# A change to a kernel

A Trainium2 kernel in raw Bass. Each change is traced through the code before it is run; then its result is given, and at the end why.

## The inputs

The reference program's inputs, by name, type and shape:

~~~text
x: float32 [16, 64, 64, 96]
L0_conv_W1: float32 [384, 96]
L0_conv_b1: float32 [384]
L0_conv_W2: float32 [96, 384]
L0_conv_b2: float32 [96]
L0_conv_coef: float32 [384, 3]
L1_conv_W_in: float32 [384, 96]
L1_conv_conv_w: float32 [192, 3]
L1_conv_conv_b: float32 [192]
L1_conv_W_x: float32 [38, 192]
L1_conv_W_dt: float32 [192, 6]
L1_conv_b_dt: float32 [192]
L1_conv_A_log: float32 [192, 16]
L1_conv_D: float32 [192]
L1_conv_W_out: float32 [96, 192]
~~~

## The kernel

This version passes the check below. Parts that the changes do not touch are left out, as marked.

~~~python
from contextlib import ExitStack
import numpy as np
import concourse.bass as bass
from concourse import mybir
F32 = mybir.dt.float32
BF16 = mybir.dt.bfloat16
ALU = mybir.AluOpType
ACT = mybir.ActivationFunctionType
NS, HH, WW, C = 16, 64, 64, 96
L = HH * WW
GROUP = 3
HID = 384
NF = HID // 128
GW, GH = 100, 98
NB = GW // 4
BC = 4 * GH
DI, DSTATE, RANK = 192, 16, 6
T = 512
NC8 = L // T
NJ, NQ = DI // 32, DSTATE // 4
NU = NJ * NQ
NG = NU // 3
NHC, NAV, NHS = 6, 8, 6
XB_H = 8
LEAD = 2
RING = 3
BATCH = 8
OUT_AT = 20
AT = {
    "pe": dict(pb=1, red=5),
    "act": dict(xn=8, y=(18, 6), d=13, mid=23, batch=16),
    "dve": dict(),
    "pool": dict(u=23, bc=(17, 20), y=(18, 9)),
    "sp": dict(rd=(1, 2, 3, 4), ru=(7, 9, 11, 13), cs=(15, 16, 17, 18), dl=20, du=3, x1=19, out=23),
}
LAG = {"pe": 0, "act": 4, "dve": 2, "pool": 1, "sp": 1}
UNRINGED = ("SLD", "WLD", "DLD", "WARM")
BATCHED = ("X", "Z", "DBC", "DT")
def s_steps():
    out = []
    for b in range(HH // XB_H):
        out += [("ST", b), ("SA", b), ("SB", b)]
    return out
def w_steps():
    out = []
    for b in range(NB + 3):
        if b < NB:
            out.append(("W_up", b))
        if 1 <= b <= NB:
            out += [("W_f", b - 1, f) for f in range(NF)]
        if b >= 3 and (b % 2 == 0 or b == NB + 2):
            out.append(("W_dn", (b - 3) // 2))
        if 2 <= b <= NB + 1:
            out.append(("W_2", b - 2))
    return out
def d_steps():
    return [(h, k) for k in range(NC8) for h in ("D_lo", "D_hi")]
W_HEAD = 72
S_LAST, W_FIRST, W_LAST, D_FIRST, D_LAST = 86, 106, 91, 101, 136
X_AT, Z_AT, DBC_AT, DT_AT = (10, 7), (11, 11), 15, 18
KEEP_FREE = tuple(range(9, 11))
PE_US = {"ST": 0.45, "SA": 0.70, "SB": 0.70, "W_up": 0.70, "W_f": 0.71, "W_2": 2.10, "W_dn": 0.75, "D_lo": 1.20, "D_hi": 1.20,
         "X": 2.72, "Z": 0.92, "DBC": 1.82, "DT": 0.50, "OUT": 2.70, "WARM": 0.215}
PE_PB, PE_RED = 0.22, 1.00
WARM_TO = 4.8
OFFSET = {"S": 2, "D": 1}
def even(steps, lo, hi):
    free = [p for p in range(lo, hi + 1) if p % NU not in KEEP_FREE]
    return [(free[i * len(free) // len(steps)], st) for i, st in enumerate(steps)]
def loads(lo, hi, rows):
    load = {}
    for p in range(lo, hi + 1):
        load[p] = PE_PB * (p % 3 == AT["pe"]["pb"]) + PE_RED * ((p - AT["pe"]["red"]) % 3 == 0)
    for p, st in rows:
        if lo <= p <= hi:
            load[p] += PE_US.get(st[0], 0.2)
    return load
def level(steps, lo, hi, rows):
    load = loads(lo, hi, rows)
    groups = {}
    for p in range(lo, hi + 1):
        groups.setdefault((p - 1) // 3, []).append(p)
    for limit in range(300, 1200, 5):
        out, todo = [], list(steps)
        for slots in groups.values():
            room = limit / 100 * len(slots) / 3 - sum(load[p] for p in slots)
            share = room / len(slots)
            for i, p in enumerate(slots):
                while (todo and p % NU not in KEEP_FREE and room >= PE_US[todo[0][0]] / 2
                       and room > share * (len(slots) - 1 - i)):
                    room -= PE_US[todo[0][0]]
                    out.append((p, todo.pop(0)))
        if not todo:
            return out
    raise ValueError("the steps find no place")
def warm(rows):
    load = loads(0, NC8 * NU - 1, rows)
    out = []
    for p in range(3, NC8 * NU, 3):
        short = WARM_TO - load[p] - load[p - 1] - load[p - 2]
        out += [(p, ("WARM", p, i)) for i in range(int(short / PE_US["WARM"]))]
    return out
def mamba_rows(k, z_only=False):
    at = k * NU
    rows = [(at + Z_AT[t], ("Z", k, t)) for t in range(2)]
    if not z_only:
        rows += [(at + X_AT[t], ("X", k, t)) for t in range(2)] + [(at + DBC_AT, ("DBC", k))]
        rows += [(at + DT_AT, ("DT", k, t)) for t in range(2)]
    return rows
def stage_rows(s, w_head, w_tail, d, beside=()):
    rows, w = [], w_steps()
    if s:
        rows += [(0, ("SLD", 0))] + even(s_steps(), 3, S_LAST) + [(S_LAST + 5, ("SG1", 0)), (S_LAST + 10, ("SG2", 0))]
    if d:
        rows += [(D_FIRST - 6, ("DLD", 0)), (D_FIRST - 2, ("DG", 0))] + even(d_steps(), D_FIRST, D_LAST)
        rows += [(D_LAST + 5, ("DG1", 0)), (D_LAST + 10, ("DG2", 0))]
    if w_tail:
        rows += level(w[W_HEAD:], 0, W_LAST, rows + list(beside))
    if w_head:
        rows += [(S_LAST + 4, ("WLD", 0)), (W_FIRST - 3, ("WG", 0))] + even(w[:2], W_FIRST - 8, W_FIRST - 6)
        rows += level(w[2:W_HEAD], W_FIRST, NC8 * NU - 1, rows + list(beside))
    return rows
def padded(rows):
    rows = sorted(rows, key=lambda r: r[0])
    n = sum(st[0] not in UNRINGED for _, st in rows)
    return rows + [(rows[-1][0], ("PAD", i)) for i in range(-n % RING)]
def plan_of(kind):
    rows = []
    for k in range(NC8):
        if kind != "last" or k < NC8 - LEAD:
            rows += mamba_rows(k)
        elif k == NC8 - LEAD:
            rows += mamba_rows(k, True)
        rows.append((k * NU + OUT_AT, ("PAD", -1) if kind == "first" and k == 0 else ("OUT", k)))
    if kind == "last":
        rows.append((NC8 * NU + OUT_AT, ("OUT", NC8)))
        return padded(rows)
    rows = stage_rows(kind != "tail", kind != "tail", True, True, rows) + rows
    return padded(rows + (warm(rows) if kind != "tail" else []))
def plan_before():
    rows = [r for r in stage_rows(False, True, False, False) if r[0] > 140]
    for k in (NC8 - 2, NC8 - 1):
        rows += [r for r in mamba_rows(k) if not (k == NC8 - 2 and r[1][0] == "Z")]
    return padded(rows)
def head_before():
    return [st for p, st in stage_rows(True, True, False, False) if 90 <= p <= 140]
def alone(*streams):
    rows = []
    for steps in streams:
        rows += [(i / len(steps), st) for i, st in enumerate(steps)]
    return padded(rows)
def build(nc, A):
    ctx = ExitStack()
    with ctx:
        def sb(name, shape, dt=F32):
            return ctx.enter_context(nc.sbuf_tensor(name, shape, dt))
        def ps(name, shape):
            return ctx.enter_context(nc.psum_tensor(name, shape, F32))
        def sem(name):
            return ctx.enter_context(nc.semaphore(name))
        t1_d = nc.dram_tensor("t1_scratch", [NS, GW, HH * C], F32, kind="Internal").ap()
        v2_d = nc.dram_tensor("v2_scratch", [NS, HH, GW, C], F32, kind="Internal").ap()
        xt_d = nc.dram_tensor("xt_scratch", [NS, C, L], F32, kind="Internal").ap()
        x1_d = nc.dram_tensor("x1_scratch", [NS, C, L], F32, kind="Internal").ap()
        dl_d = nc.dram_tensor("delta_scratch", [2, DI, T], F32, kind="Internal").ap()
        du_d = nc.dram_tensor("deltax_scratch", [2, DI, T], F32, kind="Internal").ap()
        dc_d = nc.dram_tensor("c_scratch", [2, DSTATE, T], F32, kind="Internal").ap()
# ... lines 168 to 170 left out
        dn_w = sb("dn_w", [GW, 96])
# ... lines 172 to 192 left out
        xb = sb("xb", [128, 2, 4, C])
# ... lines 194 to 199 left out
        rr = sb("rr", [GW, 2, 4, C])
# ... lines 201 to 214 left out
        gnd = sb("gnd", [C, 2])
# ... lines 216 to 246 left out
        py = ps("py", [128, 512])
        ld_w = sem("ld_w")
        sp_passed = sem("sp_passed")
        zset = sem("zset")
        setup_v = sem("setup_v")
        setup_a = sem("setup_a")
        pe_conv = sem("pe_conv")
        cb_free = [sem(f"cb_free{i}") for i in range(RING)]
        xb_ld = [sem("xb_ld0"), sem("xb_ld1")]
        t1_st = sem("t1_st")
        t1_ld = [sem("t1_ld0"), sem("t1_ld1")]
        v2_st = [sem("v2_st0"), sem("v2_st1")]
        rr_ld = [sem("rr_ld0"), sem("rr_ld1")]
        xs_bn = sem("xs_bn")
        x1_bn = sem("x1_bn")
        dve_m = [sem("dve_ms"), sem("dve_md")]
        act_dd = sem("act_dd")
        act_v = [sem("act_vs"), sem("act_vd")]
        xt_st = sem("xt_st")
        xt_ld = [sem("xt_ld0"), sem("xt_ld1")]
        x1_st = [sem("x1_st0"), sem("x1_st1")]
        act_w = sem("act_w")
        pool_w = sem("pool_w")
        pool_s = sem("pool_s")
        pool_d = sem("pool_d")
# ... lines 272 to 290 left out
        pool_hc = sem("pool_hc")
        pe_red = sem("pe_red")
        act_y = sem("act_y")
        act_d = sem("act_d")
        pool_y = sem("pool_y")
        pool_g = sem("pool_g")
        out_st = sem("out_st")
        xtok = A["x"].rearrange("s h w c -> s (h w) c")
        otok = A["out"].rearrange("s h w c -> s (h w) c")
        def tok(ap, s, t0_, n):
            v = ap[bass.ds(s, 1), t0_:t0_ + n, :].rearrange("o t c -> (o t) c")
            return v.rearrange("(i p) c -> p i c", p=128)
        loads = [
            (up_w[:, :, :], A["up_w"]), (up_h[:, :], A["up_h"]), (dn_h[:, :], A["dn_h"]),
            (dn_w[:, :], A["dn_w"]), (ident[:, :], A["ident"]), (gavg[:, :], A["gavg"]),
            (w1t[:, :], A["W1T"]), (w2t[:, :, :], A["W2T"].rearrange("(f p) c -> p f c", p=128)),
            (g2[:, 0, :, 0:C], A["W1"].rearrange("(f p) c -> p f c", p=128)),
            (b1t[:, :], A["b1"]),
            (coef[:, :, :], A["coef"].rearrange("(f p) k -> p f k", p=128)),
# ... lines 310 to 319 left out
            (wdt[32:32 + RANK, :], A["WdtT"]), (wdt[96:96 + RANK, :], A["WdtT"]),
            (wx[:, :, 0:RANK + 2 * DSTATE], A["WxT"].rearrange("(t p) e -> p t e", p=C)),
            (wx[:, :, 96:96 + RANK], A["WxT"][:, 2 * DSTATE:2 * DSTATE + RANK].rearrange("(t p) e -> p t e", p=C)),
        ]
        N_FREE = len(loads) - 2
        HEAD = w_steps()[:W_HEAD] + [("WLD", 0), ("WG", 0)]
        SETUP_STEPS = 3
        N_SETUP = 12
        BEFORE = [alone([("SLD", 0)] + s_steps() + [("SG1", 0), ("SG2", 0)]),
                  alone([("WLD", 0), ("WG", 0)] + w_steps(), [("SLD", 0)] + s_steps()),
                  alone([("DLD", 0), ("DG", 0)] + d_steps() + [("DG1", 0), ("DG2", 0)], head_before()), plan_before()]
        FIRST, FULL, TAIL, LAST = [plan_of(kind) for kind in ("first", "full", "tail", "last")]
        LOOPS = NS - 2
        def ringed(plan):
            return sum(st[0] not in UNRINGED for _, st in plan)
        UF = ringed(FULL)
        starts = [SETUP_STEPS]
        for plan in BEFORE:
            starts.append(starts[-1] + ringed(plan))
        base_full = starts[-1]
        base_tail = base_full + LOOPS * UF
        assert ringed(FIRST) == UF and UF % RING == 0 and all(v % RING == 0 for v in starts)
        class Steps:
            def __init__(self, plan, base, thirds, s, prev=None, whole_w=False):
                self.plan, self.base, self.thirds, self.s, self.prev = plan, base, thirds, s, prev
                self.whole_w = whole_w
                self.at = {st: i for i, st in enumerate(st for _, st in plan if st[0] not in UNRINGED)}
            def find(self, st, user):
                if st in self.at and (st not in HEAD or user in HEAD or self.whole_w):
                    return self.at[st]
                before = {p: i for i, p in enumerate(p for _, p in self.prev if p[0] not in UNRINGED)}
                return before[st] - len(before)
            def sample(self, st):
                if st[0][0] == "W":
                    return self.s + (2 if st in HEAD and not self.whole_w else 1)
                return self.s + OFFSET[st[0][0]]
            def done(self, i):
                return count(pe_conv, self.base + i + 1)
            def freed(self, i):
                return count(cb_free[i % RING], self.thirds + (i // RING + 1))
            def freed_all(self, steps):
                last = [max([i for i in steps if i % RING == p], default=None) for p in range(RING)]
                return [(cb_free[p], self.freed(i)) for p, i in enumerate(last) if i is not None]
        def run(when, unit_fn, step_fn, a_fn, c_fn):
            def iteration(st, chunks, units, last=False):
                todo = list(st.plan)
                for k in chunks:
# ... lines 367 to 374 left out
                for _, step in todo:
                    step_fn(st, step)
            for plan, base, s, whole_w in zip(BEFORE[:3], starts, (-2, -1, -1), (False, True, False)):
                st = Steps(plan, base, base // RING, s, None, whole_w)
                for _, step in plan:
                    step_fn(st, step)
            iteration(Steps(BEFORE[3], starts[3], starts[3] // RING, -1, BEFORE[2]), (NC8 - 2, NC8 - 1), False)
            iteration(Steps(FIRST, base_full, base_full // RING, 0, BEFORE[3]), range(NC8), True)
            for s in range(1, LOOPS):
# ... lines 384 to 388 left out
        def count(sm, v):
            return max(v, 0)
        def ahead(s, k):
            return (s, k + LEAD) if k + LEAD < NC8 else (s + 1, k + LEAD - NC8)
        block = ctx.enter_context(nc.Block())
        @block.sync
        def _(sp):
            for dst, src in loads[:N_FREE]:
                sp.dma_start(dst, src).then_inc(ld_w, 16)
            sp.wait_ge(zset, count(zset, 3))
            sp.sem_inc(sp_passed, 1)
            for dst, src in loads[N_FREE:]:
                sp.dma_start(dst, src).then_inc(ld_w, 16)
            def load_xb(x, b):
                sp.dma_start(xb[:, b % 2], tok(xtok, x, b * T, T)).then_inc(xb_ld[b % 2], 16)
            def load_t1(w, m):
                src = t1_d[bass.ds(w, 1)].rearrange("o w f -> (o w f)").rearrange(
                    "(i p c) -> p i c", p=128, c=C)[:, 5 * m:5 * m + 5, :]
                sp.dma_start(t1r[:, m % 2], src).then_inc(t1_ld[m % 2], 16)
            def load_rr(d, m):
                src = v2_d[bass.ds(d, 1), 4 * m:4 * m + 4].rearrange("o h w c -> (o h) w c").rearrange(
                    "h w c -> w h c")
                sp.dma_start(rr[:, m % 2], src).then_inc(rr_ld[m % 2], 16)
            def load_xt(d, k):
                src = xt_d[bass.ds(d, 1), :, k * T:(k + 1) * T].rearrange("o c t -> (o c) t")
                sp.dma_start(xt[:, k % 2], src).then_inc(xt_ld[k % 2], 16)
            def step(st, key):
                name, b = key[:2]
                if name in BATCHED or name in ("OUT", "PAD", "WARM"):
                    return
                x = st.sample(key)
                i = st.at.get(key)
                if name == "SLD":
                    load_xb(x, 0)
                    load_xb(x, 1)
                if name == "WLD":
                    sp.wait_ge(t1_st, count(t1_st, (x + 1) * 128))
                    sp.sem_inc(sp_passed, 1)
                    load_t1(x, 0)
                    load_t1(x, 1)
                if name == "DLD":
                    sp.wait_ge(v2_st[0], count(v2_st[0], (x + 1) * (16 * 7)))
                    sp.sem_inc(sp_passed, 1)
                    sp.wait_ge(v2_st[1], count(v2_st[1], (x + 1) * (16 * 6)))
                    sp.sem_inc(sp_passed, 1)
                    sp.wait_ge(xt_st, count(xt_st, (x + 1) * 128))
                    sp.sem_inc(sp_passed, 1)
                    for m in range(2):
                        load_rr(x, m)
                        load_xt(x, m)
                if name == "SB":
                    for bank_free, n_free in st.freed_all([i, st.find(("SA", b), key)]):
                        sp.wait_ge(bank_free, n_free)
                        sp.sem_inc(sp_passed, 1)
                    dst = t1_d[bass.ds(x, 1), :, b * XB_H * C:(b + 1) * XB_H * C].rearrange(
                        "o w f -> (o w) f")
                    sp.dma_start(dst, t1s[:, :, :].rearrange("p h c -> p (h c)"))\
                        .then_inc(t1_st, 16)
                    if b + 2 < HH // XB_H:
# ... lines 448 to 460 left out
                    dst = v2_d[x, :, 8 * b:8 * b + rows // 16, :].rearrange("h (e w) c -> e h (w c)", w=4)
                    sp.dma_start(dst, v2s[0:rows, b % 2]).then_inc(v2_st[b % 2], 16)
                if name == "ST":
                    sp.wait_ge(cb_free[i % RING], st.freed(i))
                    sp.sem_inc(sp_passed, 1)
                    dst = xt_d[bass.ds(x, 1), :, b * T:(b + 1) * T].rearrange("o c t -> (o c) t")
                    sp.dma_start(dst, xs[:, :]).then_inc(xt_st, 16)
                if name in ("D_lo", "D_hi"):
                    m = 2 * b + (name == "D_hi")
                    if m + 2 < 2 * NC8:
                        sp.wait_ge(pe_conv, st.done(i))
                        sp.sem_inc(sp_passed, 1)
                        load_rr(x, m + 2)
                if name == "D_hi" and b + 2 < NC8:
                    load_xt(x, b + 2)
                if name == "D_hi":
                    for bank_free, n_free in st.freed_all([i, st.find(("D_lo", b), key)]):
                        sp.wait_ge(bank_free, n_free)
                        sp.sem_inc(sp_passed, 1)
                    dst = x1_d[bass.ds(x, 1), :, b * T:(b + 1) * T].rearrange("o c t -> (o c) t")
                    sp.dma_start(dst, x1s[:, b % 2]).then_inc(x1_st[b % 2], 16)
            def load_x1c(s, k):
                for p in range(2):
                    sp.wait_ge(x1_st[p], count(x1_st[p], (s + 1) * 64))
                    sp.sem_inc(sp_passed, 1)
                sp.wait_ge(act_xn, count(act_xn, (s * NC8 + k) * 2))
                sp.sem_inc(sp_passed, 1)
                src = x1_d[bass.ds(s, 1), :, k * T:(k + 1) * T].rearrange("o c t -> (o c) t")
                sp.dma_start(x1c[:, :], src).then_inc(x1c_ld, 16)
            def load_x1o(s, k):
                src = x1_d[bass.ds(s, 1), :, k * T:(k + 1) * T].rearrange("o c t -> (o c) t")
                sp.dma_start(x1o[:, :], src).then_inc(x1o_ld, 16)
            def a_part(st, k, n):
                s2, k2 = ahead(st.s, k)
# ... lines 495 to 509 left out
            def c_part(st, k, n):
                G = st.s * NC8 + k
                at = AT["sp"]
                if not ((G < -1 or G + 1 >= NS * NC8)):
                    p = (k + 1) % 2
                    if n == at["du"]:
# ... lines 516 to 533 left out
                    for r in range(4):
# ... lines 535 to 541 left out
                        if n == at["cs"][r]:
                            src = dc_d[p].rearrange("(q r) f -> r q f", r=4)[r].partition_broadcast(32)
                            sp.dma_start(cs[rows, p], src).then_inc(cs_ld[p], 16)
                if n == at["out"] and not (G < 1):
                    i = st.at[("OUT", k)]
# ... lines 547 to 562 left out
        def _(pe):
            pe.wait_ge(ld_w, count(ld_w, 16 * len(loads)))
            pe.wait_ge(setup_v, count(setup_v, 5))
            for f in range(NF):
                mm = pe.matmul(cb[0:C, 0, 0:C], g2[:, 0, f, 0:C], g2[:, 1, f, 0:C], start=(f == 0), stop=(f == NF - 1))
            mm.then_inc(pe_conv, 1)
            for f in range(NF):
                mm = pe.matmul(cb[0:C, 1, 0:1], w2t[:, f, :], fcst[:, f:f + 1], start=(f == 0), stop=(f == NF - 1))
            mm.then_inc(pe_conv, 1)
            pe.transpose(cb[0:C, 2, 0:C], ident[0:C, 0:C], ident[0:C, 0:C]).then_inc(pe_conv, 1)
            pe.wait_ge(setup_v, count(setup_v, N_SETUP))
            pe.wait_ge(setup_a, count(setup_a, 2))
            def step(st, key):
# ... lines 576 to 592 left out
                if name in BATCHED:
                    batched(st, key, bank).then_inc(pe_conv, 1)
                    return
                if name == "OUT":
                    out(st, b, bank).then_inc(pe_conv, 1)
                    return
                x = st.sample(key)
                if name == "ST":
                    pe.wait_ge(xb_ld[b % 2], count(xb_ld[b % 2], x * 64 + (b // 2 + 1) * 16))
                    for j in range(4):
                        mm = pe.transpose(bank[0:C, 128 * j:128 * j + 128], xb[:, b % 2, j, :], ident[:, :])
                elif name in ("SA", "SB"):
                    r = int(name == "SB")
                    half = slice(64 * r, 64 * r + 64)
                    mm = pe.matmul(bank[0:GW, 0:4 * C], up_w[half, r, :],
                                   xb[half, b % 2].rearrange("p i c -> p (i c)"), start=True, stop=True)
                elif name in ("SG1", "DG1"):
                    v = int(name == "DG1")
                    pe.wait_ge(dve_m[v], count(dve_m[v], x + 1))
                    mm = pe.matmul(bank[0:C, 0:1], gavg[:, :], mv[:, v, 0:1], start=True, stop=True)
                elif name in ("SG2", "DG2"):
                    v = int(name == "DG2")
                    pe.wait_ge(act_v[v], count(act_v[v], x + 1))
                    mm = pe.matmul(bank[0:C, 0:1], gavg[:, :], vv[:, v:v + 1], start=True, stop=True)
                elif name == "WG":
                    pe.wait_ge(pool_s, count(pool_s, x * 2 + 2))
                    for f in range(NF):
                        mm = pe.matmul(bank[:, f:f + 1], w1t[:, 128 * f:128 * f + 128], gnx[:, 1:2],
                                       start=True, stop=True)
                elif name == "W_up":
                    for e in range(2):
                        i2 = 2 * b + e
                        m = i2 // 5
                        if i2 % 5 == 0 or e == 0:
                            pe.wait_ge(t1_ld[m % 2], count(t1_ld[m % 2], x * 80 + (m // 2 + 1) * 16))
                        mm = pe.matmul(bank[0:C, e * 2 * GH:(e + 1) * 2 * GH], t1r[:, m % 2, i2 % 5, :],
                                       up_h[:, :], start=True, stop=True)
                elif name == "W_f":
                    f = key[2]
                    if f == 0:
                        pe.wait_ge(act_w, count(act_w, x * 2 + 2))
                    mm = pe.matmul(bank[:, 0:BC], w1a[:, 128 * f:128 * f + 128], xu[:, b % 2, :],
                                   start=True, stop=True)
                elif name == "W_2":
                    for j in range(4):
                        for f in range(NF):
                            mm = pe.matmul(bank[0:GH, C * j:C * j + C], g2[:, b % 2, f, GH * j:GH * j + GH],
                                           w2c[:, f, :], start=(f == 0), stop=(f == NF - 1))
                elif name == "W_dn":
                    for e in range(2 * b, min(2 * b + 2, NB)):
                        half = slice(HH * (e % 2), HH * (e % 2) + HH)
                        mm = pe.matmul(bank[half, 0:4 * C], dn_h[:, :], vr[:, e % 2, :], start=True, stop=True)
                elif name == "DG":
                    pe.wait_ge(pool_w, count(pool_w, x * 2 + 2))
                    mm = pe.matmul(bank[0:C, 0:1], wlin[:, :], gnd[:, 1:2], start=True, stop=True)
                elif name in ("D_lo", "D_hi"):
                    hf = int(name == "D_hi")
                    m = 2 * b + hf
                    if hf == 0:
                        pe.wait_ge(xt_ld[b % 2], count(xt_ld[b % 2], x * 64 + (b // 2 + 1) * 16))
                    pe.wait_ge(rr_ld[m % 2], count(rr_ld[m % 2], x * 128 + (m // 2 + 1) * 16))
                    o = bank[0:C, 0:4 * 96].rearrange("c (h w) -> c h w", h=4)
                    pe.matmul(o[:, :, 0:WW], wtot[:, :],
                              xt[:, b % 2, hf * 256:hf * 256 + 256].rearrange("c (h w) -> c h w", h=4),
                              start=True, stop=False, skip_group_check=True)
                    for j in range(4):
                        mm = pe.matmul(o[:, j, :], rr[:, m % 2, j, :], dn_w[:, :], start=False, stop=(j == 3),
                                       skip_group_check=True)
                mm.then_inc(pe_conv, 1)
            def batched(st, key, bank):
                name, k = key[:2]
                s2, k2 = ahead(st.s, k)
                G2 = s2 * NC8 + k2
                if name == "X":
                    t = key[2]
                    pe.wait_ge(act_xn, count(act_xn, G2 * 2 + 2))
                    for tap in range(3):
                        mm = pe.matmul(bank[0:C, :], wtap[:, tap, t, :], xn[:, k2 % 2, tap:tap + T],
                                       start=(tap == 0), stop=(tap == 2))
                    return mm
                if name == "Z":
                    t = key[2]
                    return pe.matmul(bank[0:C, :], winz[:, C * t:C * t + C], xn[:, (k + 1) % 2, 2:T + 2],
                                     start=True, stop=True)
                if name == "DBC":
                    for t in range(2):
                        mm = pe.matmul(bank[:, :], wx[:, t, :], xcs[:, k2 % 4, t, :], start=(t == 0), stop=(t == 1))
                    return mm
                t = key[2]
                rows = slice(32 + 64 * t, 32 + 64 * t + RANK)
                return pe.matmul(bank[0:C, :], wdt[rows, C * t:C * t + C], dbc[rows, :], start=True, stop=True)
            def out(st, k, bank):
                G = st.s * NC8 + k
                p = (k - 1) % 4
                pe.wait_ge(pool_g, count(pool_g, G * 2))
                pe.wait_ge(x1o_ld, count(x1o_ld, G * 16))
                for b in range(4):
                    tb = slice(128 * b, 128 * b + 128)
                    o = bank[:, C * b:C * b + C]
                    for t in range(2):
                        pe.matmul(o, xcs[:, p, t, tb], wo[:, t, :], start=(t == 0), stop=False)
                    mm = pe.matmul(o, x1o[:, tb], ident[0:C, 0:C], start=False, stop=True)
                return mm
            def spread_b(G, k, g):
                if g == 0:
                    pe.wait_ge(pool_bc, count(pool_bc, G * 2 + 2))
                pe.wait_ge(dve_bu, count(dve_bu, G * NG + g))
                pe.matmul(pb[:, :], selb[:, g % NQ, :], bc3[:, k % 4, :], start=True, stop=True).then_inc(pe_b, 1)
            def reduce(s, k, g):
                G = s * NC8 + k
                hf, q = g // NQ, g % NQ
                pe.wait_ge(pool_hc, count(pool_hc, G * NU + 3 * g + 3))
                if q == 0:
                    pe.wait_ge(act_y, count(act_y, G * 2 + hf))
                for j in range(3):
                    mm = pe.matmul(py[32 * j:32 * j + 32, :], rsel[:, :], hc[:, (3 * g + j) % NHC, :],
                                   start=(q == 0), stop=(q == NQ - 1), skip_group_check=True)
                mm.then_inc(pe_red, 1)
            def unit(s, k, n):
                G = s * NC8 + k
                if G == 0 and n == 0:
                    spread_b(G, k, 0)
                if n % 3 == AT["pe"]["pb"]:
                    if n // 3 + 1 < NG:
                        spread_b(G, k, n // 3 + 1)
                    elif not (G + 1 == NS * NC8):
                        spread_b(G + 1, k + 1, 0)
                if n % 3 == AT["pe"]["red"] % 3 and n >= AT["pe"]["red"]:
                    reduce(s, k, (n - AT["pe"]["red"]) // 3)
            def c_part(st, k, n):
                G = st.s * NC8 + k
                late = n + NU - AT["pe"]["red"]
                if late < NU and late % 3 == 0 and not (G < 1):
                    reduce(st.s + (k - 1) // NC8, (k - 1) % NC8, late // 3)
            run(lambda row: row[0], unit, step, lambda st, k, n: None, c_part)
        @block.scalar
        def _(act):
            act.wait_ge(ld_w, count(ld_w, 16 * len(loads)))
            act.activation(nega[:, :, :], nega[:, :, :], ACT.Exp).then_inc(setup_a, 1)
            act.activation(selb[:, :, :].rearrange("p q m -> p (q m)"), sels, ACT.Copy).then_inc(setup_a, 1)
            act.wait_ge(setup_v, count(setup_v, N_SETUP))
            n_dd = [0]
            def step(st, key):
                if key[0] in UNRINGED or key[0] in ("PAD", "DG"):
                    return
                name, b = key[:2]
                i = st.at[key]
                bank = cb[:, i % RING]
                fr = cb_free[i % RING]
                if name in BATCHED:
                    batched(st, key, i)
                    return
                if name == "OUT":
                    G = st.s * NC8 + b
# ... lines 747 to 750 left out
                x = st.sample(key)
                if name in ("SG1", "DG1"):
                    v = int(name == "DG1")
                    act.wait_ge(dve_m[v], count(dve_m[v], x + 1))
                    act.wait_ge(pe_conv, st.done(i))
                    act.activation(mg[:, v:v + 1], bank[0:C, 0:1], ACT.Copy, scale=-1.0).then_inc(fr, 1)
                    act.wait_ge(fr, st.freed(i))
                    n_dd[0] += 1
                    act.activation(dd[:, v:v + 1], mg[:, v:v + 1], ACT.Square, bias=mv[:, v, 0:1]).then_inc(act_dd, 1)
                    act.wait_ge(act_dd, count(act_dd, n_dd[0]))
                    act.activation(vv[:, v:v + 1], dd[:, v:v + 1], ACT.Identity, bias=mv[:, v, 1:2]).then_inc(act_v[v], 1)
                    return
                if name in ("SG2", "DG2"):
                    v = int(name == "DG2")
                    act.wait_ge(pe_conv, st.done(i))
                    act.activation(ve[:, v:v + 1], bank[0:C, 0:1], ACT.Identity, bias=eps[:, :]).then_inc(fr, 1)
                    return
                if name == "WG":
                    act.wait_ge(pool_s, count(pool_s, x * 2 + 2))
                    act.wait_ge(pe_conv, st.done(i))
                    act.wait_ge(pool_w, count(pool_w, x * 2))
                    act.activation(w1a[:, :], w1t[:, :], ACT.Copy, scale=gnx[:, 0:1]).then_inc(act_w, 1)
                    act.activation(gnd[:, :], gnx[:, :], ACT.Copy).then_inc(act_w, 1)
                    return
                out = None
                if name in ("SA", "SB"):
# ... lines 777 to 779 left out
                    out = t1s[:, :, :].rearrange("p (i r) c -> p i r c", r=2)[:, :, par, :]
                    src = bank[0:GW, 0:4 * C].rearrange("p (i c) -> p i c", i=4)
                elif name == "W_up":
                    out, src = xu[:, b % 2, :], bank[0:C, 0:BC]
                elif name == "W_2":
                    out, src = vr[:, b % 2, :], bank[0:GH, 0:4 * C]
                elif name == "W_dn":
                    act.wait_ge(v2_st[b % 2], count(v2_st[b % 2], x * (16 * (7 - b % 2)) + (b // 2) * 16))
                    rows = HH * min(2, NB - 2 * b)
                    out, src = v2s[0:rows, b % 2, :], bank[0:rows, 0:4 * C]
                elif name == "ST":
                    act.wait_ge(xt_st, count(xt_st, x * 128 + b * 16))
                    act.wait_ge(xs_bn, count(xs_bn, x * 8 + b))
                    out, src = xs[:, :], bank[0:C, :]
                if out is not None:
                    act.wait_ge(pe_conv, st.done(i))
                    act.activation(out, src, ACT.Copy).then_inc(fr, 1)
                elif name == "W_f":
                    f = key[2]
                    act.wait_ge(pe_conv, st.done(i))
                    if b == 0 and f == 0:
                        w = st.find(("WG", 0), key)
                        act.wait_ge(cb_free[w % RING], st.freed(w))
                    act.activation(g2[:, b % 2, f, :], bank[:, 0:BC], ACT.Square, bias=b1a[:, f:f + 1]).then_inc(fr, 1)
                elif name in ("D_lo", "D_hi"):
                    hf = int(name == "D_hi")
                    act.wait_ge(pe_conv, st.done(i))
                    if b == 0:
                        g = st.find(("DG", 0), key)
                        act.wait_ge(cb_free[g % RING], st.freed(g))
                    act.wait_ge(x1_st[b % 2], count(x1_st[b % 2], x * 64 + (b // 2) * 16))
                    act.wait_ge(x1_bn, count(x1_bn, x * 8 + b - 1))
                    act.activation(x1s[:, b % 2, 256 * hf:256 * hf + 256].rearrange("c (h w) -> c h w", h=4),
                                   bank[0:C, 0:384].rearrange("c (h w) -> c h w", h=4)[:, :, 0:WW],
                                   ACT.Identity, bias=cst[:, 0:1]).then_inc(fr, 1)
            def batched(st, key, i):
                name, k = key[:2]
                s2, k2 = ahead(st.s, k)
                G2 = s2 * NC8 + k2
                bank = cb[0:C, i % RING, :]
                full = cb[:, i % RING, :]
                fr = cb_free[i % RING]
                if name == "X":
                    t = key[2]
                    act.wait_ge(pe_conv, st.done(i))
                    act.activation(xcs[:, k2 % 4, t, :], bank, ACT.Silu, bias=tapb[:, t:t + 1]).then_inc(fr, 1)
                elif name == "Z":
                    t = key[2]
                    act.wait_ge(pool_g, count(pool_g, (G2 - LEAD) * 2))
                    act.wait_ge(pe_conv, st.done(i))
                    act.activation(zs[:, (k + 1) % 2, t, :], bank, ACT.Silu).then_inc(fr, 1)
                elif name == "DBC":
                    act.wait_ge(dc_st, count(dc_st, G2 * 16))
                    act.wait_ge(pe_conv, st.done(i))
                    act.wait_ge(pool_bc, count(pool_bc, G2 * 2))
                    act.activation(bc3[0:DSTATE, k2 % 4, :], full[0:DSTATE, :], ACT.Copy).then_inc(act_hi, 1)
                    act.activation(dbc[:, :], full, ACT.Copy).then_inc(fr, 1)
                else:
                    t = key[2]
                    act.wait_ge(du_st, count(du_st, G2 * 16))
                    act.wait_ge(pe_conv, st.done(i))
                    act.activation(dlt[:, t, :], bank, ACT.Softplus, bias=bdt[:, t:t + 1]).then_inc(fr, 1)
            def unit(s, k, n):
                G = s * NC8 + k
                j = 3 * (n // 12) + n % 3
                q = n // 3 % NQ
                if n == 0:
                    act.wait_ge(rd_ld[k % 2], count(rd_ld[k % 2], s * (4 * 64) + (k // 2 + 1) * 64))
                act.wait_ge(dve_h, count(dve_h, G * NU + n + 1 - NAV))
                act.activation(av[:, n % NAV, :], rep_d[:, k % 2, j, :], ACT.Exp, scale=nega[:, q, j:j + 1])\
                    .then_inc(act_a, 1)
            def a_part(st, k, n):
# ... lines 852 to 863 left out
                act.wait_ge(act_xn, count(act_xn, G2 * 2))
                act.activation(xn[:, k2 % 2, 0:2], zero2[:, :] if k2 == 0 else xn[:, (k2 - 1) % 2, T:T + 2], ACT.Copy)\
                    .then_inc(act_xn, 1)
                act.wait_ge(x1c_ld, count(x1c_ld, (G2 + 1) * 16))
                act.activation(xn[:, k2 % 2, 2:T + 2], x1c[:, :], ACT.Identity,
                               bias=gna[:, 1:2], scale=gna[:, 0:1]).then_inc(act_xn, 1)
            def when(row):
                if row[1][0] in ("X", "Z"):
                    return row[1][1] * NU + AT["act"]["batch"]
                return row[0] + LAG["act"]
            def c_part(st, k, n):
                if n == AT["act"]["d"] and 0 <= st.s * NC8 + k + 1 < NS * NC8:
                    for hf in range(2):
                        xc = xcs[:, (k + 1) % 4, hf, :]
                        act.wait_ge(pool_u, count(pool_u, st.s * NC8 + k + 2))
                        act.activation(xc, xc, ACT.Copy, scale=dskip[:, hf:hf + 1]).then_inc(act_d, 1)
                G = st.s * NC8 + k - (AT["act"]["y"].index(n) if n in AT["act"]["y"] else 0)
                if n in AT["act"]["y"] and not (G < 0) and not (n == AT["act"]["y"][0] and k == NC8):
                    hf = AT["act"]["y"].index(n)
                    act.wait_ge(pool_y, count(pool_y, G * 2 + hf))
                    act.wait_ge(pe_red, count(pe_red, G * NG + (hf + 1) * NQ))
                    act.activation(yv[:, :], py[0:C, :], ACT.Copy).then_inc(act_y, 1)
            run(when, unit, step, a_part, c_part)
        @block.vector
        def _(dve):
# ... lines 889 to 896 left out
            def setup(ins):
                n_set[0] += 1
                ins.then_inc(setup_v, 1)
                dve.wait_ge(setup_v, count(setup_v, n_set[0]))
# ... lines 901 to 909 left out
            dve.wait_ge(setup_a, count(setup_a, 2))
            setup(dve.tensor_scalar(nega[:, :, :], nega[:, :, :], -1.0, None, ALU.mult))
            dve.wait_ge(pe_conv, count(pe_conv, 3))
            dve.tensor_copy(wlin[:, :], cb[0:C, 0, 0:C]).then_inc(cb_free[0], 1)
            dve.tensor_tensor(cbase[:, :], cb[0:C, 1, 0:1], b2t[:, :], ALU.add).then_inc(cb_free[1], 1)
            dve.tensor_copy(spare[:, 2:3], cb[0:C, 2, 0:1]).then_inc(cb_free[2], 1)
            assert n_set[0] == N_SETUP
            def step(st, key):
                name, b = key[:2]
                if name in ("SLD", "WLD", "DLD", "WARM", "SG1", "SG2", "DG1", "DG2") or name in BATCHED or name == "OUT":
                    return
                i = st.at[key]
                bank = cb[:, i % RING]
                fr = cb_free[i % RING]
                if name == "PAD":
                    dve.wait_ge(pe_conv, st.done(i))
                    dve.tensor_copy(spare[:, i % RING:i % RING + 1], bank[0:C, 0:1]).then_inc(fr, 1)
                    return
                x = st.sample(key)
                if name == "ST":
                    dve.wait_ge(fr, st.freed(i))
                    dve.bn_stats(bst[:, 0, b, :], xs[:, :]).then_inc(xs_bn, 1)
                    if b == 7:
                        dve.wait_ge(xs_bn, count(xs_bn, x * 8 + 8))
                        dve.wait_ge(act_v[0], count(act_v[0], x))
                        dve.bn_aggr(mv[:, 0, :], bst[:, 0].rearrange("c a b -> c (a b)")).then_inc(dve_m[0], 1)
                elif name == "D_hi":
                    for bank_free, n_free in st.freed_all([i, st.find(("D_lo", b), key)]):
                        dve.wait_ge(bank_free, n_free)
                    dve.bn_stats(bst[:, 1, b, :], x1s[:, b % 2, :]).then_inc(x1_bn, 1)
                    if b == 7:
                        dve.wait_ge(x1_bn, count(x1_bn, x * 8 + 8))
                        dve.wait_ge(act_v[1], count(act_v[1], x))
                        dve.bn_aggr(mv[:, 1, :], bst[:, 1].rearrange("c a b -> c (a b)")).then_inc(dve_m[1], 1)
                elif name == "WG":
                    dve.wait_ge(pe_conv, st.done(i))
                    dve.tensor_tensor(b1a[:, :], bank[:, 0:NF], b1t[:, :], ALU.add).then_inc(fr, 1)
                elif name == "DG":
                    dve.wait_ge(pe_conv, st.done(i))
                    dve.tensor_tensor(cst[:, :], bank[0:C, 0:1], cbase[:, :], ALU.add).then_inc(fr, 1)
            def unit(s, k, n):
                G = s * NC8 + k
# ... lines 952 to 961 left out
                dve.wait_ge(act_a, count(act_a, G * NU + n + 1))
                start = state[:, g, n % 3:n % 3 + 1] if k > 0 else zero_state[:, 0:1]
                dve.tensor_tensor_scan(hs[:, n % NHS, :], av[:, n % NAV, :], b3[:, n % 3, :], start, ALU.mult, ALU.add)\
                    .then_inc(dve_h, 1)
            run(lambda row: row[0] + LAG["dve"], unit, step, lambda st, k, n: None, lambda st, k, n: None)
        @block.gpsimd
        def _(pool):
            pool.wait_ge(zset, count(zset, 3))
            def step(st, key):
                if key[0] == "DLD":
                    x = st.sample(key)
                    pool.wait_ge(act_w, count(act_w, x * 2 + 2))
                    pool.tensor_tensor(wtot[:, :], wlin[:, :], gnd[:, 0:1].broadcast_to([C, C]), ALU.mult).then_inc(pool_w, 1)
                    pool.wait_ge(pool_w, count(pool_w, x * 2 + 1))
                    pool.tensor_tensor(wtot[:, :], wtot[:, :], ident[0:C, 0:C], ALU.add).then_inc(pool_w, 1)
                if key[0] in ("SG2", "DG2"):
                    v = int(key[0] == "DG2")
                    x = st.sample(key)
                    i = st.at[key]
                    pool.wait_ge(cb_free[i % RING], st.freed(i))
                    if v:
                        pool.wait_ge(act_gn, count(act_gn, x))
                    else:
                        pool.wait_ge(act_w, count(act_w, x * 2))
                    gn = gn1 if v else gnx
                    made = pool_d if v else pool_s
                    pool.tensor_tensor(gn[:, 0:1], ve[:, v:v + 1], mhalf[:, :], ALU.pow).then_inc(made, 1)
                    pool.wait_ge(made, count(made, x * 2 + 1))
                    pool.tensor_tensor(gn[:, 1:2], mg[:, v:v + 1], gn[:, 0:1], ALU.mult).then_inc(made, 1)
            def unit(s, k, n):
                G = s * NC8 + k
                g = n // 3
                if n == 0:
                    pool.wait_ge(cs_ld[k % 2], count(cs_ld[k % 2], s * (4 * 64) + (k // 2 + 1) * 64))
                if n % 3 == 0:
                    pool.wait_ge(pe_red, count(pe_red, G * NG + g + 1 - NHC // 3))
                pool.wait_ge(dve_h, count(dve_h, G * NU + n + 1))
                pool.tensor_tensor(hc[:, n % NHC, :], hs[:, n % NHS, :], cs[:, k % 2, g % NQ, :], ALU.mult)\
                    .then_inc(pool_hc, 1)
                if n % 3 == 2:
                    pool.tensor_copy(state[:, g, :], hs[:, n % NHS - 2:n % NHS + 1, T - 1]).then_inc(pool_st, 1)
            def a_part(st, k, n):
                if n in AT["pool"]["bc"]:
                    s2, k2 = ahead(st.s, k)
                    G2 = s2 * NC8 + k2
                    if st.s >= 0:
# ... lines 1008 to 1010 left out
                        if n == AT["pool"]["y"][0]:
                            pool.wait_ge(pool_g, count(pool_g, (G2 - LEAD) * 2 + 1))
                    else:
                        pool.wait_ge(pool_s, count(pool_s, 4))
                        pool.wait_ge(pool_u, count(pool_u, G2))
# ... lines 1016 to 1030 left out
            def c_part(st, k, n):
# ... lines 1032 to 1034 left out
                G = st.s * NC8 + k - hf
# ... lines 1036 to 1046 left out
    def up(n):
        j, w = np.arange(n)[:, None], np.arange(64)[None, :]
        a = np.exp(2j * np.pi * k * (j / n - w / 64)[..., None]).sum(-1).real
        return (a + 2 * np.cos(2 * np.pi * 32 * j / n) * (-1.0) ** w) / 64
    def down(n):
        i, j = np.arange(64)[:, None], np.arange(n)[None, :]
        a = np.exp(2j * np.pi * k * (i / 64 - j / n)[..., None]).sum(-1).real
        return (a + np.cos(2 * np.pi * 32 * j / n) * (-1.0) ** i) / n
# ... lines 1055 to 1059 left out
    dn_w = np.zeros((GW, 96), np.float32)
    dn_w[:, 0:64] = down(GW).T
    return up_w, up_h, down(GH).T.astype(np.float32), dn_w
def selectors():
    sel = np.zeros((96, 2 * NQ, 128), np.float32)
    for q in range(2 * NQ):
        for m in range(128):
            for part in range(3):
                sel[32 * part + 4 * q + m // 32, q, m] = 1
    rsel = np.tile(np.eye(32, dtype=np.float32), (4, 1))
    return sel.reshape(96, -1), rsel
def kernel(**inputs):
# ... lines 1072 to 1074 left out
    up_w, up_h, dn_h, dn_w = resampling()
# ... lines 1076 to 1092 left out
    aps = {k[3:]: nc.dram_tensor(k, a.shape, mybir.dt.from_np(a.dtype), kind="ExternalInput").ap()
           for k, a in arrays.items()}
    aps["out"] = nc.dram_tensor("out", (NS, HH, WW, C), F32, kind="ExternalOutput").ap()
# ... lines 1096 to 1099 left out
~~~

## The check

Each version is built for the chip and then run in the instruction-level simulator with its race detector on. The run must end, and the outputs must be finite and agree with the reference within bounds. A version can fail by a data race, a semaphore race, a deadlock, NaN or inf, wrong values, a read of memory that it has not written, or a refusal by the build. The simulator fills memory that was never written with NaN and refuses most reads of bytes that still belong to an earlier tile. The race detector takes semaphore waits and drains, with what follows from them, as order. Queue order serves between TensorE's matmuls and transposes, except in the row-tile case below; on another engine it does not order a compute instruction's write after an earlier compute instruction's read, whatever the distance. It also counts as data races, when nothing orders them, two engines on one PSUM bank and 32-partition quadrant, reads included; two matmuls from different row tiles of one tiling mode into one bank and quadrant; and two Pool instructions in which different Q7 cores both read or both write the same 16 partitions, the cores being counted from each operand's start partition. A wait on an engine's compute instruction covers its earlier compute instructions. Most reads of SBUF or PSUM bytes last written under another tensor's name are refused, padding included.

## Change 1, to the kernel above

~~~diff
--- before.py
+++ after.py
@@ -34,7 +34,7 @@
     "sp": dict(rd=(1, 2, 3, 4), ru=(7, 9, 11, 13), cs=(15, 16, 17, 18), dl=20, du=3, x1=19, out=23),
 }
 LAG = {"pe": 0, "act": 4, "dve": 2, "pool": 1, "sp": 1}
-UNRINGED = ("SLD", "WLD", "DLD", "WARM")
+UNRINGED = ("SLD", "WLD", "DLD", "DW", "WARM")
 BATCHED = ("X", "Z", "DBC", "DT")
 def s_steps():
     out = []
@@ -63,6 +63,7 @@
          "X": 2.72, "Z": 0.92, "DBC": 1.82, "DT": 0.50, "OUT": 2.70, "WARM": 0.215}
 PE_PB, PE_RED = 0.22, 1.00
 WARM_TO = 4.8
+DW_AT = 60
 OFFSET = {"S": 2, "D": 1}
 def even(steps, lo, hi):
     free = [p for p in range(lo, hi + 1) if p % NU not in KEEP_FREE]
@@ -112,7 +113,7 @@
     if s:
         rows += [(0, ("SLD", 0))] + even(s_steps(), 3, S_LAST) + [(S_LAST + 5, ("SG1", 0)), (S_LAST + 10, ("SG2", 0))]
     if d:
-        rows += [(D_FIRST - 6, ("DLD", 0)), (D_FIRST - 2, ("DG", 0))] + even(d_steps(), D_FIRST, D_LAST)
+        rows += [(DW_AT, ("DW", 0)), (D_FIRST - 6, ("DLD", 0)), (D_FIRST - 2, ("DG", 0))] + even(d_steps(), D_FIRST, D_LAST)
         rows += [(D_LAST + 5, ("DG1", 0)), (D_LAST + 10, ("DG2", 0))]
     if w_tail:
         rows += level(w[W_HEAD:], 0, W_LAST, rows + list(beside))
@@ -256,7 +257,7 @@
         t1_st = sem("t1_st")
         t1_ld = [sem("t1_ld0"), sem("t1_ld1")]
         v2_st = [sem("v2_st0"), sem("v2_st1")]
-        rr_ld = [sem("rr_ld0"), sem("rr_ld1")]
+        rr_ld = [sem(f"rr_ld{p}") for p in range(4)]
         xs_bn = sem("xs_bn")
         x1_bn = sem("x1_bn")
         dve_m = [sem("dve_ms"), sem("dve_md")]
@@ -297,6 +298,8 @@
         out_st = sem("out_st")
         xtok = A["x"].rearrange("s h w c -> s (h w) c")
         otok = A["out"].rearrange("s h w c -> s (h w) c")
+        def rows_of(m):
+            return rr[:, m % 4] if m % 4 < 2 else xb[0:GW, m % 4 - 2]
         def tok(ap, s, t0_, n):
             v = ap[bass.ds(s, 1), t0_:t0_ + n, :].rearrange("o t c -> (o t) c")
             return v.rearrange("(i p) c -> p i c", p=128)
@@ -327,7 +330,7 @@
         N_SETUP = 12
         BEFORE = [alone([("SLD", 0)] + s_steps() + [("SG1", 0), ("SG2", 0)]),
                   alone([("WLD", 0), ("WG", 0)] + w_steps(), [("SLD", 0)] + s_steps()),
-                  alone([("DLD", 0), ("DG", 0)] + d_steps() + [("DG1", 0), ("DG2", 0)], head_before()), plan_before()]
+                  alone([("DW", 0), ("DLD", 0), ("DG", 0)] + d_steps() + [("DG1", 0), ("DG2", 0)], head_before()), plan_before()]
         FIRST, FULL, TAIL, LAST = [plan_of(kind) for kind in ("first", "full", "tail", "last")]
         LOOPS = NS - 2
         def ringed(plan):
@@ -408,7 +411,7 @@
             def load_rr(d, m):
                 src = v2_d[bass.ds(d, 1), 4 * m:4 * m + 4].rearrange("o h w c -> (o h) w c").rearrange(
                     "h w c -> w h c")
-                sp.dma_start(rr[:, m % 2], src).then_inc(rr_ld[m % 2], 16)
+                sp.dma_start(rows_of(m), src).then_inc(rr_ld[m % 4], 16)
             def load_xt(d, k):
                 src = xt_d[bass.ds(d, 1), :, k * T:(k + 1) * T].rearrange("o c t -> (o c) t")
                 sp.dma_start(xt[:, k % 2], src).then_inc(xt_ld[k % 2], 16)
@@ -433,9 +436,10 @@
                     sp.sem_inc(sp_passed, 1)
                     sp.wait_ge(xt_st, count(xt_st, (x + 1) * 128))
                     sp.sem_inc(sp_passed, 1)
-                    for m in range(2):
+                    for m in range(4):
                         load_rr(x, m)
-                        load_xt(x, m)
+                        if m < 2:
+                            load_xt(x, m)
                 if name == "SB":
                     for bank_free, n_free in st.freed_all([i, st.find(("SA", b), key)]):
                         sp.wait_ge(bank_free, n_free)
@@ -467,10 +471,10 @@
                     sp.dma_start(dst, xs[:, :]).then_inc(xt_st, 16)
                 if name in ("D_lo", "D_hi"):
                     m = 2 * b + (name == "D_hi")
-                    if m + 2 < 2 * NC8:
+                    if m + 4 < 2 * NC8:
                         sp.wait_ge(pe_conv, st.done(i))
                         sp.sem_inc(sp_passed, 1)
-                        load_rr(x, m + 2)
+                        load_rr(x, m + 4)
                 if name == "D_hi" and b + 2 < NC8:
                     load_xt(x, b + 2)
                 if name == "D_hi":
@@ -643,20 +647,22 @@
                         half = slice(HH * (e % 2), HH * (e % 2) + HH)
                         mm = pe.matmul(bank[half, 0:4 * C], dn_h[:, :], vr[:, e % 2, :], start=True, stop=True)
                 elif name == "DG":
-                    pe.wait_ge(pool_w, count(pool_w, x * 2 + 2))
+                    pe.wait_ge(act_w, count(act_w, x * 2 + 2))
                     mm = pe.matmul(bank[0:C, 0:1], wlin[:, :], gnd[:, 1:2], start=True, stop=True)
                 elif name in ("D_lo", "D_hi"):
                     hf = int(name == "D_hi")
                     m = 2 * b + hf
+                    if m == 0:
+                        pe.wait_ge(pool_w, count(pool_w, x * 2 + 2))
                     if hf == 0:
                         pe.wait_ge(xt_ld[b % 2], count(xt_ld[b % 2], x * 64 + (b // 2 + 1) * 16))
-                    pe.wait_ge(rr_ld[m % 2], count(rr_ld[m % 2], x * 128 + (m // 2 + 1) * 16))
+                    pe.wait_ge(rr_ld[m % 4], count(rr_ld[m % 4], x * 64 + (m // 4 + 1) * 16))
                     o = bank[0:C, 0:4 * 96].rearrange("c (h w) -> c h w", h=4)
                     pe.matmul(o[:, :, 0:WW], wtot[:, :],
                               xt[:, b % 2, hf * 256:hf * 256 + 256].rearrange("c (h w) -> c h w", h=4),
                               start=True, stop=False, skip_group_check=True)
                     for j in range(4):
-                        mm = pe.matmul(o[:, j, :], rr[:, m % 2, j, :], dn_w[:, :], start=False, stop=(j == 3),
+                        mm = pe.matmul(o[:, j, :], rows_of(m)[:, j, :], dn_w[:, :], start=False, stop=(j == 3),
                                        skip_group_check=True)
                 mm.then_inc(pe_conv, 1)
             def batched(st, key, bank):
@@ -731,7 +737,6 @@
             act.activation(nega[:, :, :], nega[:, :, :], ACT.Exp).then_inc(setup_a, 1)
             act.activation(selb[:, :, :].rearrange("p q m -> p (q m)"), sels, ACT.Copy).then_inc(setup_a, 1)
             act.wait_ge(setup_v, count(setup_v, N_SETUP))
-            n_dd = [0]
             def step(st, key):
                 if key[0] in UNRINGED or key[0] in ("PAD", "DG"):
                     return
@@ -812,6 +817,7 @@
                     act.activation(x1s[:, b % 2, 256 * hf:256 * hf + 256].rearrange("c (h w) -> c h w", h=4),
                                    bank[0:C, 0:384].rearrange("c (h w) -> c h w", h=4)[:, :, 0:WW],
                                    ACT.Identity, bias=cst[:, 0:1]).then_inc(fr, 1)
+            n_dd = [0]
             def batched(st, key, i):
                 name, k = key[:2]
                 s2, k2 = ahead(st.s, k)
@@ -916,7 +922,7 @@
             assert n_set[0] == N_SETUP
             def step(st, key):
                 name, b = key[:2]
-                if name in ("SLD", "WLD", "DLD", "WARM", "SG1", "SG2", "DG1", "DG2") or name in BATCHED or name == "OUT":
+                if name in ("SLD", "WLD", "DLD", "DW", "WARM", "SG1", "SG2", "DG1", "DG2") or name in BATCHED or name == "OUT":
                     return
                 i = st.at[key]
                 bank = cb[:, i % RING]
@@ -968,7 +974,7 @@
         def _(pool):
             pool.wait_ge(zset, count(zset, 3))
             def step(st, key):
-                if key[0] == "DLD":
+                if key[0] == "DW":
                     x = st.sample(key)
                     pool.wait_ge(act_w, count(act_w, x * 2 + 2))
                     pool.tensor_tensor(wtot[:, :], wlin[:, :], gnd[:, 0:1].broadcast_to([C, C]), ALU.mult).then_inc(pool_w, 1)
~~~

### Trace

1. The hunks in order:
   - `UNRINGED` gains "DW".
   - `DW_AT = 60` is new.
   - `stage_rows` adds a DW row at 60.
   - `rr_ld` grows from two to four semaphores.
   - `rows_of(m)` gives `rr` for m%4 in 0,1 and `xb[0:GW]` for 2,3.
   - `BEFORE[2]` puts DW in front of DLD and DG.
   - `load_rr` takes the new targets. DLD loads four row sets and two xt. The reload goes from m+2 to m+4.
   - PE: DG waits on `act_w`, D_lo with m=0 waits on `pool_w`, and the `rr_ld` counts change.
   - ACT: `n_dd` moves. DVE: the skip list gains DW.
   - Pool: the wtot block runs at DW instead of DLD.

2. `rr_ld` counts. A sample has m=0..15, four loads per semaphore, which is 64. The wait is `x * 64 + (m // 4 + 1) * 16`: m=0 gives 16, m=6 gives 32 on rr_ld2, m=15 gives 64 on rr_ld3, and sample 1 starts at 80. The reload of m+4 follows `sp.wait_ge(pe_conv, st.done(i))`, and that PE step waited for load m. So one load per semaphore is in flight, as the Trainium skill's DMA page asks. Closed.

3. Does `xb` still hold S data when DLD writes it? On sp, SB waits `freed_all([i, SA])`, so b=7 is evacuated and all PE reads of xb are over. The last S row is at most 86 and DLD is at 95. In `BEFORE[2]`, S ended in `BEFORE[1]`. In the other direction, SLD of the next iteration overwrites slots read for m=14,15; D_hi b=7 on sp waits `freed_all([i, D_lo])`, after both PE steps. The shape [100,4,C] equals rr's, F32, starting at partition 0. Closed.

4. `load_xt(x, b + 2)` relies on PE being done with xt[b%2]. It runs for b≤5. At D_hi the pe_conv wait holds for 2b+5<16, which is also b≤5. Closed exactly.

5. wtot at row 60: does pool overwrite it while PE still reads the previous sample's? Pool's DG2 step, earlier in its own order, waits `cb_free` of DG2, whose matmul PE issues after every D step. Its gnd input comes from WG at row 103 of the preceding iteration, covered by `act_w >= x*2+2`. The new `pool_w` wait at m=0 covers wtot for D. `n_dd` is a closure set before `run`. Closed. PE's lines 576 to 592 are left out, so how DW is skipped there is unseen.

6. The gnd buffer: DG on PE reads `gnd[:,1:2]`. ACT overwrites gnd at the next sample's WG after `pe_conv, st.done(i)` of WG and `pool_w >= x*2`. What orders DG's read before that write? The pe_conv wait covers DG only if PE issues DG before WG. In the full plan DG is at 99 and WG at 103, so it holds. `plan_before` has no DG.

7. `BEFORE[2]` merges two streams by `i / len(steps)`. The D stream now has 3+16+2 = 21 entries: DW 0, DLD 0.0476, DG 2/21 = 0.0952. In the kernel before, it was 20 long with DG at 1/20 = 0.05. The other stream is `head_before()`, N rows beginning SG1, SG2, WLD, WG, then W_up 0 and 1. So WG is at 3/N. The question is N: WG precedes DG if N ≥ 32.

8. N is 6 plus the `level` steps at rows 106..140. The range 106..191 has 28 full groups and one of two slots, each with load 1.22 (0.22 + 1.00), as no other rows fall there. The 70 steps cost 3·0.71 + 7·4.93 + 5·5.68 + 1.41 = 66.45, so the limit is near (66.45 + 35.38)/28.67 = 3.55.
   - Try 3.55, room 2.33 per group: W_f×3; up,f,f; f,W_2; up,f,f; f,W_2; up,f,f; f,dn; W_2; up,f,f; f,W_2; up,f,f; f,dn.
   - The twelve groups from 106 to 141 hold 3+3+2+3+2+3+2+1+3+2+3+2 = 29, the last two both at row 139.
   - At that limit a five-step block takes two groups and a six-step block three, about 31 groups in all against 29 present. So the accepted limit is somewhat higher and packs at least about as many early.
   
   Hence N is about 35, and 26 level steps would already suffice. WG sits at about 0.086, before DG at 0.095.

9. The order in `BEFORE[2]` on PE is therefore SG1, SG2, WG, DG, with ring indices 0,1,2,3. Previously DG at 0.05 came ahead of WG. Values: s=-1, D has x=0, and WG (in HEAD, `whole_w` False) has x=1.
   - ACT at WG waits `pool_s >= 4`, `pe_conv` of index 2 and `pool_w >= 2`, then writes `gnd[:, :]` for sample 1.
   - PE at DG (index 3) waits `act_w >= 2`, already met by sample 0's WG in `BEFORE[1]`, and reads `gnd[:, 1:2]`, meant for sample 0.
   - ACT's wait on index 2 does not cover index 3.
   - `pool_w >= 2` is met by DW, which is now separate from DG.
   - A ring wait for bank 0 would concern SG1, index 0, not WG.
   
   Nothing printed orders ACT's write and PE's read.

10. Could a hang come first? Pool does DW (`act_w >= 2` met), then SG2. ACT passes WG after `pool_w >= 2`. PE's DG needs nothing from the new gnd. DVE takes WG and then DG. No cycle appears.

11. Weighing: the xb sharing is closed by SB's and D_hi's `freed_all` waits. The gnd conflict follows from the fixed plan order of `BEFORE[2]`. Depending on timing, DG may also read sample 1's bias, which would give wrong values, but the unordered pair is there whatever the timing. The forecast is a data race on gnd between ScalarE's copy at WG of sample 1 and TensorE's DG of sample 0.

Verdict before the run: it fails with a data race (chance of passing: 8 in 100).

### Result

The version failed with a data race.

~~~text
RaceCondition: Single-core race (core 0)
WRITE(gnd) without proper synchronization with prior op READ(gnd) which is PE instruction #567, but this WRITE is only synchronized with PE instructions through #566.
Prior Instruction I-11355 :  PE Matmult wait:S[act_w]>=2 out=[dt.float32@cb_set:[[1536, 96], [1, 1]]] in=[dt.float32@gnd_set+1:[[2, 96], [1, 1]], dt.float32@wlin_set:[[96, 96], [1, 96]]] start_tensor_calc=True stop_tensor_calc=True tile_size=(128, 128) tile_position=(0, 0)  update:S[pe_conv]++1
Current Instruction I-38659 : ACT Activation out=[dt.float32@gnd_set:[[2, 96], [1, 2]]] in=[dt.float32@gnx_set:[[2, 96], [1, 2]], 0, 1, 0] func=ActivationFunctionType.Copy  update:S[act_w]++1
~~~

## Trying a fix

Step 9 found this: PE #567, I-11355, is DG's read; I-38659 is WG's copy into `gnd`, whose wait on WG's matmul reaches only #566. Step 7 names the setter: DW lengthens the D stream. A repair must restore DG before WG; a separate DW stream also keeps DLD before WLD.

~~~diff
--- before.py
+++ after.py
@@ -331,5 +331,5 @@
         BEFORE = [alone([("SLD", 0)] + s_steps() + [("SG1", 0), ("SG2", 0)]),
                   alone([("WLD", 0), ("WG", 0)] + w_steps(), [("SLD", 0)] + s_steps()),
-                  alone([("DW", 0), ("DLD", 0), ("DG", 0)] + d_steps() + [("DG1", 0), ("DG2", 0)], head_before()), plan_before()]
+                  alone([("DLD", 0), ("DG", 0)] + d_steps() + [("DG1", 0), ("DG2", 0)], head_before(), [("DW", 0)]), plan_before()]
         FIRST, FULL, TAIL, LAST = [plan_of(kind) for kind in ("first", "full", "tail", "last")]
         LOOPS = NS - 2
~~~

DG returns to 1/20, before WG at about 0.086, so ACT's `pe_conv` wait at WG covers DG. DW sits at 0, ahead of SG2 on Pool, and needs only `act_w >= 2` from `BEFORE[1]`; no cycle follows. Ring counts stay the same, since DW is unringed. The full plan already has DG at 99 and WG at 103. What remains is a second fault in the shared `xb` or in left-out lines, which the first race may have hidden. Chance of passing: 88 in 100.

The patched version passed the check.

The run confirms that `xb` sharing, the counts and the DW split pass once DG leads; the patched version was not run on a chip. It is a cure: the existing `pe_conv` wait covers the read again, with no wait added or overlap given up. "A repair must restore DG before WG" is too strong: a wait in ACT's WG step on DG's `pe_conv` count would also supply the order. Protection still rests on list position.

## Why change 1 failed

The rule comes from the check: a write on one engine needs order after another engine's earlier read, through waits and what follows from them. Before the change, DG preceded WG on PE, and a wait on an engine's compute instruction covers its earlier compute instructions, so ACT's `pe_conv` wait for WG covered DG's read as well.

A chip would be exposed too. The Trainium skill's architecture page calls unsynchronised concurrent access by engines a real hazard, and DG could take sample 1's bias. Not run on a chip.

The trace in hindsight. The forecast of the trace was right. Step 9 decided it, on the positions from steps 7 and 8.

Step 8's N "about 35" stayed an estimate because the accepted limit was not worked out; the failing run settles that N was large enough for WG to precede DG. Step 5 noted the left-out PE lines; the verdict did not need them.

The possible wrong bias in step 11 is the same fault, and the patched version has it no more.

To carry over. When a step is added to a list that is merged with another by relative position, recompute which steps change places, and for each buffer check whether an engine's wait on one step had covered another only because it was issued earlier.
